# A change to a kernel

A Trainium2 kernel in raw Bass for eight cores. Each change is traced through the code before it is run; then its result is given, and at the end why.

## The inputs

The reference program's inputs, by name, type and shape, before any split over the cores:

~~~text
x: float32 [2, 256, 512]
ctx_4096: float32 [2, 512, 512]
L0_xattn_x1_scale: float32 [1]
L0_xattn_x1_zp: float32 [1]
L0_xattn_x2_scale: float32 [1]
L0_xattn_x2_zp: float32 [1]
L0_ffn_gate_w: float32 [1376, 512]
L0_ffn_up_w: float32 [1376, 512]
L0_ffn_down_w: float32 [512, 1376]
L0_ffn_gate_scale: float32 []
L0_ffn_up_scale: float32 []
L0_ffn_down_scale: float32 []
L1_xattn_Wq: float32 [512, 4096]
L1_xattn_Wk: float32 [512, 512]
L1_xattn_Wv: float32 [512, 512]
L1_xattn_Wo: float32 [4096, 512]
L1_ffn_gate_w: float32 [512, 8]
L1_ffn_expert_w: float32 [8, 512, 512]
L2_xattn_Wq: float32 [512, 4096]
L2_xattn_Wk: float32 [512, 1024]
L2_xattn_Wv: float32 [512, 1024]
L2_xattn_Wo: float32 [4096, 512]
L2_xattn_q_norm_w: float32 [128]
L2_xattn_k_norm_w: float32 [128]
L2_ffn_w1: int32 [5504, 64]
L2_ffn_s1: float32 [11008]
L2_ffn_w2: int32 [5504, 64]
L2_ffn_s2: float32 [11008]
L2_ffn_w3: int32 [5504, 64]
L2_ffn_s3: float32 [11008]
L3_xattn_Wq: float32 [512, 512]
L3_xattn_bq: float32 [512]
L3_xattn_Wk: float32 [512, 512]
L3_xattn_bk: float32 [512]
L3_ffn_router_weight: float32 [64, 512]
L3_ffn_router_bias: float32 [64]
L3_ffn_expert_bias: float32 [64, 512]
~~~

## The kernel

This version passes the check below. Parts that the changes do not touch are left out, as marked.

~~~python
from collections import Counter
from contextlib import ExitStack
import concourse.bass as bass
from concourse import mybir
F32 = mybir.dt.float32
F32R = mybir.dt.float32r
BF16 = mybir.dt.bfloat16
I32 = mybir.dt.int32
ALU = mybir.AluOpType
ACT = mybir.ActivationFunctionType
AX = mybir.AxisListType
CORES = 8
P = 128
B, SQ, D = 2, 256, 512
SC = 512
QUARTERS = CORES // B
OWN = SQ // QUARTERS
KT = D // P
TT = SQ // P
CT = SC // P
KV = SC + SQ
KVT = KV // P
HD = 128
HEADS = 32
KV_HEADS = {2: 4, 4: 8}
GROUPS = 8
PAIR = 2
INTER = 1376
IT = -(-INTER // P)
EXPERTS = 8
ROUTED = 64
GROUP = 64
HALF = GROUP // 2
HT = 12
ROUND = 1.5 * 2.0 ** 23
MID = 128.0
BIG = 3.0e38
MSB = (4, None, ALU.arith_shift_right)
LSB = (28, 28, ALU.logical_shift_left, ALU.arith_shift_right)
def tiles_of(block):
    return TT if block <= 4 else 1
def nibble_of(kind, column):
    return int((kind * HALF + column * INTER) % (2 * GROUP) >= GROUP)
def classes(kind, nibble):
    r = [x for x in range(4) if nibble_of(kind, x) == nibble]
    return slice(r[0], r[1] + 1, r[1] - r[0])
CHUNKS = [("w1", 0), ("w3", 0), ("w1", 1), ("w3", 1), ("w1", 2), ("w3", 2), *[("w2", k) for k in range(4)]]
BUFFERS = 3
SLOT = 2048
POOL_SHARE = {"w_gu": 0.75, "w_dn": 0, "w_o4": 1, "w_xk": 1}
def parts_of(n):
    return 3 if CHUNKS[n][0] == "w2" else 2
def scaled(n):
    return [("DM", n, i) for i in range(parts_of(n))]
def chunk_width(n):
    return 3 * D if CHUNKS[n][0] == "w2" else SLOT
def slot_of(load):
    return load[0]
def array_of(load):
    return load[1]
def width_of(load):
    return {"w_dn": D, "w_gu": SLOT // 2}.get(array_of(load), SLOT)
def piece(step):
    _, load, i, n = step
    size = width_of(load) // n
    share = POOL_SHARE.get(array_of(load), 0.625)
    return i * size, i * size + int(size * share), i * size + size
def lo_parts(step):
    lo, mid, hi = piece(step)
    return int(mid > lo) + int(mid < hi)
def split(load, n=1):
    return [(k, load, i, n) for i in range(n) for k in ("HI", "LO")]
def loaded(slot, array, row):
    load = (slot, array, row)
    return [("W", load), *split(load)]
def adds(step):
# ... lines 77 to 109 left out
    if k == "X":
        return {"exp": 1}
    if k == "R":
        return {"rinv": 1, "p_ready": 1}
    if k in ("T", "KT"):
        return {"t_full": 2, "t_done": 2, "hi": 2}
# ... lines 116 to 133 left out
    def __init__(self):
        self.value = Counter(g_done=2, t_done=2)
    def at(self, sem, more=0):
        return self.value[sem] + more
    def any(self, sem, more=0):
        return self.value[sem] + more > 0
    def even(self, sem, more=0):
        return (self.value[sem] + more) % 2
    def passed(self, step):
        self.value.update(adds(step))
def followed(block, jobs):
    out = []
    for tt in range(tiles_of(block)):
        out += [*jobs[tt], ("bn", block, tt)]
    return out + [("xn", block, tt) for tt in range(tiles_of(block))]
def turned(block):
    return [("xnT", tt) for tt in range(tiles_of(block))]
def start_steps():
    return [("start",), *followed(0, [[]] * TT), ("scale",), *[("xqT", tt) for tt in range(TT)], ("quantise",),
            *loaded("A", "w_gu", 0), ("sums",), *followed(1, [[("qmm", tt)] for tt in range(TT)]),
            ("W", ("dn0", "w_dn", 0)), ("W", ("B", "w_gu", 1))]
def ffn_steps():
    def gu(i):
        return [*loaded("AB"[i % 2], "w_gu", i)] if i < IT else []
    def dn(i):
        return [*loaded(f"dn{i % 2}", "w_dn", i)] if i < IT else []
# ... lines 160 to 170 left out
def attention1_steps():
    units = 8 * GROUPS
    per_kv = units // KV_HEADS[2]
    def brought(load, n):
        parts = split(load, n)
        return [[("W", load), *parts[0:2]], *[parts[i:i + 2] for i in range(2, 2 * n, 2)]]
# ... lines 177 to 180 left out
    for u in range(units - 2):
        j, r = divmod(u, 8)
        more = j + 1 < GROUPS
        out += [("S", u + 2), ("T", u), ("X", u + 2)]
        if r == 0 and j:
            out += [("PV", 2 * j - 1)]
        if r == 1 and j:
            out += [("Wo", 2)]
        if r == 2 and j:
            out += [("Wo", 3)]
        if r == 3 and more:
            out += [("q", j + 1, 0)]
        if u % per_kv in (per_kv - 6, per_kv - 4) and per_kv < u < units - per_kv:
            out += [("K", u // per_kv + 1, (u % per_kv - per_kv + 6) // 2)]
        if u == 0:
# ... lines 196 to 200 left out
        if r == 7:
            out += [("Wo", 1)]
        if r == 2 and j:
            pieces = brought(("B", "w_o2", j), 4)
        if r == 6 and j + 2 < GROUPS:
            pieces = brought(("A", "w_q2", j + 2), 4)
        if r == 6 and j + 2 == GROUPS:
            pieces = brought(("A", "w_ex", 0), 4)
        out += [*(pieces.pop(0) if pieces else []), ("R", u + 2)]
    return out + [("W", ("B", "w_ex", 1)), ("W", ("A", "w_ex", 2)), ("T", units - 2), ("Wo", 0), ("T", units - 1), ("Wo", 1), ("PV", 2 * GROUPS - 1),
                  *followed(3, [[("Wo", 2)], [("Wo", 3)]])]
def experts_steps():
    loads = [("AB"[e % 2], "w_ex", e) for e in range(EXPERTS)] + [("A", "w_v4", 0)]
    keys = ("C", "w_k4", 0)
    out = [("begin",), *turned(3), *split(loads[1], 2), *[("E", 0, tt) for tt in range(TT)], *[("gate", tt) for tt in range(TT)]]
    for e in range(EXPERTS - 1):
        out += [("W", loads[n]) for n in (e + 3,) if n < len(loads)]
        out += [("EX", e, tt) for tt in range(TT)] + split(loads[e + 2], 2)
        out += [("E", e + 1, tt) for tt in range(TT)]
        out += [*([("W", keys)] if e == 0 else []), *(split(keys, 4)[2 * e - 2:2 * e] if e else [])]
    return out + followed(4, [[("EX", EXPERTS - 1, tt)] for tt in range(TT)])
# ... lines 222 to 224 left out
    def queries(g):
        return ("B" if g == 0 else "A" if g % 2 else "Q", "w_q4", g)
    def of_queries(g):
        return [("W", queries(g))] if g < n_kv else []
    def of_output(g):
        return split(("B", "w_o4", g), 2)
    def weights(slot, array, g):
        return [("W", (slot, array, g))] if g < n_kv else []
    def of(k, g):
        return [(k, g)] if g < n_kv else []
    def fill(g):
        if g >= half:
            return []
        return [("KN", m, 1) for m in range(2 * g + 2, 2 * g + 4)] if g < 2 else [("V", m, 1) for m in range(3 * g - 6, 3 * g - 3)]
    def scores(g):
        return [[[(k, u)] if g < n_kv else [] for k in "SXR"] for u in (2 * g, 2 * g + 1)]
    second_k = ("C", "w_k4", 1)
    (s0, x0, r0), (s1, x1, r1) = scores(0)
    out = [("begin",), ("KN", 0, 0), ("W", queries(0)), ("KN", 1, 0), *turned(4),
           ("KN", 2, 0), ("KN", 3, 0), *[("V", m, 0) for m in range(CT)], *[("KN", m, 0) for m in range(CT, KVT)],
           ("W", queries(1)), ("W", second_k), ("QT", 0), ("W", ("B", "w_o4", 0)), ("KT", 0), ("V", CT, 0), *split(second_k, 2), ("W", ("C", "w_v4", 1)),
           ("V", CT + 1, 0), ("W", queries(2)),
           ("QN", 0), *s0, *s1, *x0, *r0, *x1, *r1,
           ("KN", 0, 1), ("KT", 1), ("KN", 1, 1), ("QT", 1), ("W", queries(3))]
    second = split(("C", "w_v4", 1), 2)
    plain = n_kv - 2
    for g in range(n_kv):
        (s0, x0, r0), (s1, x1, r1) = scores(g + 1)
        b = of_output(g) if g < plain else []
        keys = split(("C", "w_xk", 0), 2)
        brought = {half - 1: [("PK", 0), ("SC", 0), ("PK", 1), ("SC", 1)], half + 1: [("PK", 2), ("SC", 2), ("W", ("E", "w_o4", n_kv - 1)), ("PK", 3)],
                   half + 2: [("SC", 3), ("PK", 4)]}.get(g, [])
        if g == n_kv - 1:
            out += [("T", 2 * g), ("DM", 2, 0), ("Wp", g - 1), ("T", 2 * g + 1), ("DM", 2, 1), ("SC", 4), ("PK", 5), ("ck", 1),
                    ("PP", g), ("DS", 3), ("PK", 6), ("DM", 3, 0), ("ck", 2), ("DM", 3, 1), ("SC", 5), ("fold4",)]
            continue
        out += [("T", 2 * g), *of("QN", g + 1), *s0, ("T", 2 * g + 1), *s1, *x0, *x1, *(scaled(g - half - 1) if g > half else []), *r0, *r1,
                *([("Wo", g - 1)] if g else []), *of("KT", g + 2), *(second[2:] if g == 2 else []), *b, *([("W", ("B", "w_o4", g + 1))] if g < plain else []),
                *([("DS", g - half)] if g >= half else []),
                *of("QT", g + 2), *of_queries(g + 4), *(keys[2 * (g - half):2 * (g - half) + 2] if g >= half else []),
                *([("ck", 0)] if g == half + 2 else []),
                *([("W", ("C", "w_xk", 0))] if g == 2 else []), ("PV" if g < plain else "PP", g), *brought, *fill(g), *(second[0:2] if g == 1 else [])]
    return out + followed(5, [[]]) + [("ck", 3)]
def ffn2_steps():
    queries, rows = ("R", "w_xq", 0), ("Q", "ctx_rows", 0)
    def dequantised(n):
        return [("DS", n), *scaled(n)]
    out = [("begin",), ("xT", 5), *dequantised(4), ("SC", 6), ("PK", 7), *dequantised(5), ("SC", 7), ("PK", 8), ("GT", 0),
           *dequantised(6), ("SC", 8), ("PK", 9), *dequantised(7), ("SC", 9), ("GT", 1), ("W", queries), ("W", rows),
           *dequantised(8), *dequantised(9), ("GT", 2), *[("D2", kind) for kind in range(4)]]
    return out + followed(6, [[("fold",)]])
def cross_steps():
    return [("begin",), ("xT", 6), ("cq",), ("cs",), ("ct",), *followed(7, [[("cpv",)]])]
def router_steps():
    return [("begin",), ("xT", 7), ("rl",), ("choose",), ("rx",), ("rt",), ("rm",)]
def blocks_of_steps(blocks):
    return [start_steps(), ffn_steps(), attention1_steps(), experts_steps(), attention2_steps(), ffn2_steps(),
            cross_steps(), router_steps()][:blocks]
def build_program(nc, ins, out, blocks=8):
    ctx = ExitStack()
    with ctx:
        sems = {}
        def sem(name):
            if name not in sems:
                sems[name] = ctx.enter_context(nc.semaphore(name))
            return sems[name]
        def sb(scope, name, shape, dt=F32):
            return scope.enter_context(nc.sbuf_tensor(name, shape, dt))
        def pair(scope, name, shape):
            return (sb(scope, name + "_hi", shape, F32R), sb(scope, name + "_lo", shape, F32R))
        X = sb(ctx, "X", [P, TT, D])
        H = pair(ctx, "H", [P, KT, KV])
        raw = {s: sb(ctx, "raw_" + s, [P, SLOT]) for s in "AB"}
        w = {"B": pair(ctx, "w_B", [P, SLOT])}
        ident = sb(ctx, "ident", [P, P])
        both = sb(ctx, "both", [P, P])
        ones = sb(ctx, "ones", [P, 2])
        ones_bf = sb(ctx, "ones_bf", [P, P], BF16)
        neg_half = sb(ctx, "neg_half", [P, 8])
        small = sb(ctx, "small", [P, 7])
        moments = sb(ctx, "moments", [P, TT, 6])
        mean_var = sb(ctx, "mean_var", [P, TT, 2])
        var = sb(ctx, "var", [P, TT])
        rstd = sb(ctx, "rstd", [P, TT])
        qk_w = sb(ctx, "qk_w", [P, 3])
        eps = sb(ctx, "eps", [P, 1])
        bias_c = sb(ctx, "bias_c", [P, 2, KT])
        gate_raw = sb(ctx, "gate_raw", [P, KT, EXPERTS])
        gate_w = pair(ctx, "gate_w", [P, KT, EXPERTS])
        top = sb(ctx, "top", [P, 4])
        nbias = sb(ctx, "nbias", [P, 4])
        rsum = sb(ctx, "rsum", [P, 4])
        rinv = sb(ctx, "rinv", [P, 4])
        with ExitStack() as scope:
            for s in "AC":
                w[s] = pair(scope, "w_" + s, [P, SLOT])
        with ExitStack() as scope:
            raw["Q"] = sb(scope, "raw_Q", [P, SLOT])
            raw["R"] = sb(scope, "raw_R", [P, SLOT])
        with ExitStack() as scope:
            sb(scope, "under_ffn1", [P, 4 * SLOT])
            raw["C"] = sb(scope, "raw_C", [P, SLOT])
            xn = sb(scope, "xn", [P, TT, D])
            ctx_raw = sb(scope, "ctx_raw", [P, CT, D])
            ctxT_raw = sb(scope, "ctxT_raw", [P, KT, SC])
            ctx_q = sb(scope, "ctx_q", [P, CT, D], BF16)
            xq_T = sb(scope, "xq_T", [P, KT, TT * P], BF16)
            derived = sb(scope, "derived", [P, 8])
            cz = sb(scope, "cz", [P, D])
            row_bias = sb(scope, "row_bias", [P, TT])
            q_tmp = sb(scope, "q_tmp", [P, D])
            inner = [pair(scope, f"inner{i}", [P, TT * P]) for i in range(2)]
            gated = sb(scope, "gated", [P, TT * P])
            silu = sb(scope, "silu", [P, TT * P])
            for i in range(2):
                raw[f"dn{i}"] = sb(scope, f"raw_dn{i}", [P, D])
                w[f"dn{i}"] = pair(scope, f"w_dn{i}", [P, D])
        with ExitStack() as scope:
            sb(scope, "under_attention1", [P, 4 * SLOT])
            OX = pair(scope, "OX", [P, 2, PAIR * SQ])
            PT = [pair(scope, f"PT{i}", [P, KVT, PAIR * SQ]) for i in range(2)]
            VX = pair(scope, "VX", [P, KVT, D])
            KX = [pair(scope, f"KX{i}", [P, KV]) for i in range(2)]
            QX = pair(scope, "QX", [P, 2, PAIR * SQ])
            prob = [sb(scope, f"prob{i}", [P, KV]) for i in range(2)]
        with ExitStack() as scope:
            sb(scope, "under_experts", [P, 5 * SLOT + TT * D])
            WIDE = EXPERTS + 6
            padded = sb(scope, "padded", [P, TT, WIDE])
            top8 = sb(scope, "top8", [P, TT, 8])
            left = sb(scope, "left", [P, TT, WIDE])
            chosen = sb(scope, "chosen", [P, TT, EXPERTS])
            ntop = sb(scope, "ntop", [P, TT])
            e_exp = sb(scope, "e_exp", [P, TT, EXPERTS])
            e_sum = sb(scope, "e_sum", [P, TT])
            e_inv = sb(scope, "e_inv", [P, TT])
            e_w = sb(scope, "e_w", [P, TT, EXPERTS])
        OWN4 = 4 * OWN
        with ExitStack() as scope:
            sb(scope, "under_attention2", [P, 5 * SLOT])
            XO = sb(scope, "XO", [P, KT, OWN])
            sb(scope, "beside_XO", [P, KT, OWN])
            PT4 = pair(scope, "PT4", [P, KVT, OWN4])
            VX4_0 = pair(scope, "VX4_0", [P, KVT, D])
            k_nat = [sb(scope, f"k_nat{i}", [P, KVT, 4, HD]) for i in range(2)]
            VX4 = [VX4_0, pair(scope, "VX4_1", [P, KVT, D])]
            KX4 = pair(scope, "KX4", [P, KV])
            OX4 = sb(scope, "OX4", [P, 4, 2 * OWN], F32R)
            QX4 = pair(scope, "QX4", [P, OWN4])
            prob4 = [sb(scope, f"prob4{i}", [P, KV]) for i in range(2)]
            k_ss = [sb(scope, f"k_ss{i}", [P, 4]) for i in range(2)]
            k_r = [sb(scope, f"k_r{i}", [P, 4]) for i in range(2)]
            OXP = sb(scope, "OXP", [P, 4, 2 * OWN])
            q_sq = sb(scope, "q_sq", [P, OWN4])
            qvar = sb(scope, "qvar", [P, 2])
            rq = [sb(scope, f"rq{i}", [P, 2]) for i in range(2)]
        with ExitStack() as scope:
# ... lines 382 to 386 left out
            KC = sb(scope, "KC", [P, KT, SC])
# ... lines 388 to 395 left out
            XP = sb(scope, "XP", [P, KT, OWN])
            silu2 = [sb(scope, f"silu2{i}", [P, 4, OWN]) for i in range(2)]
            XC = sb(scope, "XC", [P, KT, OWN])
            QC = sb(scope, "QC", [P, KT, P])
            stat_c = sb(scope, "stat_c", [P, 4])
            prob_c = sb(scope, "prob_c", [P, SC])
            PC = sb(scope, "PC", [P, CT * P])
            XR = sb(scope, "XR", [P, KT * P])
# ... lines 404 to 416 left out
        banks = ctx.enter_context(nc.psum_tensor("banks", [P, 8, 512], F32))
        flat = banks[:, :, :].rearrange("p b n -> p (b n)")
        S = [flat[:, 1024 * i:1024 * i + KV] for i in range(2)]
        Y = [banks[:, i, :] for i in range(4)]
        T = [banks[:, 4 + i, :] for i in range(2)]
        G = [banks[:, 6 + i, :] for i in range(2)]
        GU2 = [[Y[2], Y[3]], [Y[0], Y[1]]]
        SPAN = {0: (0, SC), 1: (SC, KV)}
        def latents(h, kt, tt):
            return h[:, kt, SC + tt * P:SC + tt * P + P]
        def latents_all(h, tt):
            return h[:, :, SC + tt * P:SC + tt * P + P]
        def f32(ap):
            return ap.bitcast(F32)
        def hi_half(stacked):
            return stacked[:, :, 0:OWN]
        def lo_half(stacked):
            return stacked[:, :, OWN:2 * OWN]
        def both_halves(ap):
            return ap.rearrange("p k (s n) -> p k s n", s=2)
        def two_copies(ap):
            return ap.unsqueeze(1).to_broadcast([P, 2, OWN])
        def twice(ap):
            return ap.unsqueeze(2).to_broadcast([P, ap.shape[1], 2, OWN])
        small_names = {n: i for i, n in enumerate(("s1", "z1", "s2", "z2", "gate", "up", "down"))}
        def sc(name):
            i = small_names[name]
            return small[:, i:i + 1]
        def probs(block, u):
            return (prob if block == 2 else prob4)[u % 2]
        def turned_probs(block, u, part, half):
            if block == 2:
                return PT[u // 4 % 2][part][:, 3 * half:3 * half + 3, (u % 4) * P:(u % 4) * P + P]
            return PT4[part][:, 3 * half:3 * half + 3, (u % 2) * P:(u % 2) * P + P]
        def values(block, m, chunk, part):
            return (VX if block <= 2 else VX4[chunk])[part][:, m, :]
        def pairs_of(bank):
            return bank.rearrange("p (t w n) -> p t w n", w=2, n=OWN)
        def walk(c, do):
            for block, steps in enumerate(blocks_of_steps(blocks)):
                for s in steps:
                    do(s, block)
                    c.passed(s)
        block = ctx.enter_context(nc.Block())
        @block.sync
        def _(sp):
            c = Counts()
            def do(step, block):
                k = step[0]
                if k == "start":
                    sp.dma_start(small[:, :], ins["small"]).then_inc(sem("dma_small"), 16)
                    sp.dma_start(X[:, :, :], ins["x"].rearrange("(t p) d -> p t d", p=P)).then_inc(sem("dma_x"), 16)
                    sp.dma_start(ctx_raw[:, :, :], ins["ctx"].rearrange("(t p) d -> p t d", p=P)).then_inc(sem("dma_ctx"), 16)
                elif k == "context":
                    sp.dma_start(ctxT_raw[:, :, :], ins["ctxT"]).then_inc(sem("dma_ctxT"), 16)
                    sp.dma_start(gate_raw[:, :, :], ins["gate_w"]).then_inc(sem("dma_gate"), 16)
                    sp.dma_start(qk_w[:, 0:2], ins["qk_norm"]).then_inc(sem("dma_qk"), 16)
                elif k == "W":
                    slot, dram, i = step[1]
                    if block == 5:
                        sp.wait_ge(sem("i_full"), c.at("i_full"))
                    if slot == "C" and block == 3:
                        sp.wait_ge(sem("g_full"), c.at("g_full"))
                    if block == 4 and slot != "C":
                        sp.wait_ge(sem("g_full"), c.at("g_full"))
                    if slot == "E":
# ... lines 483 to 487 left out
                elif k in ("PK", "SC"):
# ... lines 489 to 500 left out
                    else:
                        m = 3 * D if which == "w2" else SLOT
                        sp.dma_start(scales[n % 2][:, 0:m], ins["scale_" + which][ch]).then_inc(sem(f"dma_scale{n % 2}"), 16)
                elif k == "begin" and block == 4:
                    sp.dma_start(bias_c[:, :, :], ins["b_cross"]).then_inc(sem("dma_bc"), 16)
                elif k == "begin" and block == 5:
                    sp.wait_ge(sem("xn"), c.at("xn"))
                    sp.dma_start(r_raw[:, :, :], ins["router_w"]).then_inc(sem("dma_r"), 16)
# ... lines 509 to 515 left out
        def _(pe):
            c = Counts()
            def mm3(o, a, b, start, stop):
                nc.tensor.matmul(o, a[0], b[0], start=start, stop=False)
                nc.tensor.matmul(o, a[0], b[1], start=False, stop=False)
                return nc.tensor.matmul(o, a[1], b[0], start=False, stop=stop)
            def stacked2(o, a, b, start, stop):
                nc.tensor.matmul(o, a, b[0], start=start, stop=False)
                return nc.tensor.matmul(o, a, b[1], start=False, stop=stop)
            def folded(o, a):
                return nc.tensor.matmul(o, a, both[:, 0:OWN], start=True, stop=True)
            keys_done, queries_done = {}, {}
            keys_turned, turned_at, heads_out, summed, dequantised, landed = {}, {}, {}, {}, {}, {}
            def over(pair_, f):
                return tuple(f(t) for t in pair_)
            def bank_g():
                pe.wait_ge(sem("g_done"), c.at("g_done", -1))
                return G[c.even("g_full")]
            def bank_t(more=0):
                pe.wait_ge(sem("t_done"), c.at("t_done", more - 1))
                return T[c.even("t_full", more)]
            def weights(slot):
                pe.wait_ge(sem("lo_" + slot), c.at("lo_" + slot))
                return w[slot]
            def do(step, block):
                k = step[0]
                if k in ("xnT", "xqT", "xT"):
                    tt = 0 if k == "xT" else step[1]
                    if block == 0 and tt == 0:
                        pe.wait_ge(sem("const"), 1)
                    pe.wait_ge(sem("xn"), c.at("xn", tt + 1 - tiles_of(block)))
# ... lines 547 to 590 left out
                elif k in ("V", "KN"):
                    _, m_, chunk = step
                    w_ = weights("C" if k == "KN" or chunk else "B" if block <= 2 else "A")
                    if m_ == 0:
                        pe.wait_ge(sem("ctx_lo"), KT)
                    if m_ == CT and k == "V" and chunk == 0:
                        pe.wait_ge(sem("t_done"), c.at("t_done"))
                    g = bank_g()
# ... lines 599 to 604 left out
                elif k == "K":
                    _, g_, n = step
                    w_ = weights("C")
                    lo, hi = SPAN[n]
                    if n == 1 and g_ == 0:
                        pe.wait_ge(sem("t_done"), c.at("t_done"))
                    g = bank_g()
# ... lines 612 to 658 left out
                elif k == "S":
# ... lines 660 to 672 left out
                    if u >= 2:
                        pe.wait_ge(sem("exp"), c.at("exp", -1 if block == 2 else 0))
                    s = S[u % 2]
                    for lo, hi in SPAN.values():
# ... lines 677 to 690 left out
                elif k in ("PV", "PP"):
# ... lines 692 to 702 left out
                    m.then_inc(sem("g_full"), 1)
                elif k == "Wo" and block == 2:
                    half, tt = divmod(step[1], 2)
                    w_ = weights("B")
# ... lines 707 to 714 left out
                elif k == "Wo":
# ... lines 716 to 718 left out
                    for h in range(4):
                        for part in range(2):
                            m = nc.tensor.matmul(g, OX4[:, h, :], w_[part][:, h * D:h * D + D], start=h + part == 0,
                                                 stop=h == 3 and part == 1)
                    m.then_inc(sem("g_full"), 1)
                elif k == "Wp":
# ... lines 725 to 777 left out
                elif k == "D2":
# ... lines 779 to 781 left out
                    for m_ in range(3):
                        m = nc.tensor.matmul(Y[0], inT[:, 3 * kind + m_, :], dq[6 + kind][:, m_ * D:m_ * D + D],
                                             start=kind + m_ == 0, stop=kind == 3 and m_ == 2)
                    m.then_inc(sem("d_full"), 1)
                elif k == "ck":
# ... lines 787 to 799 left out
                            m = nc.tensor.matmul(g[:, dt * P:dt * P + P], raw["R"][:, kt * D + dt * P:kt * D + dt * P + P],
                                                 two_copies(XC[:, kt, :]), start=kt == 0, stop=kt == KT - 1)
# ... lines 802 to 836 left out
            def units_ahead(block, u, units):
                if block == 2:
                    return min(1, units - 1 - u)
                return 1 - u % 2
            walk(c, do)
        @block.scalar
        def _(act):
            c = Counts()
            copy = nc.scalar.activation
            def do(step, block):
# ... lines 847 to 890 left out
                elif k == "xnT":
                    tt = step[1]
                    act.wait_ge(sem("t_full"), c.at("t_full", 1))
                    src = T[c.even("t_full")].rearrange("p (k n) -> p k n", k=KT)
                    if block == 4 and tt == 0:
                        copy(XO[:, :, :], src[:, :, 0:OWN], ACT.Copy)
                    copy(latents_all(H[0], tt), src, ACT.Copy).then_inc(sem("hi"), 1)
# ... lines 898 to 947 left out
                elif k == "X":
# ... lines 949 to 951 left out
                    copy(probs(block, u)[:, :], S[u % 2], ACT.Exp, bias=nbias[:, u % 4:u % 4 + 1], scale=scale,
                         accum_out=rsum[:, u % 4:u % 4 + 1]).then_inc(sem("exp"), 1)
                elif k == "T":
                    u = step[1]
# ... lines 956 to 959 left out
                elif k == "PV":
# ... lines 961 to 964 left out
                    else:
                        copy(hi_half(OX4), g[:, 0:OWN4].rearrange("p (h n) -> p h n", n=OWN), ACT.Copy).then_inc(sem("hi"), 1)
                elif k == "gate" and step[1] == TT - 1:
                    act.wait_ge(sem("e_bias"), 1)
                    for tt in range(TT):
# ... lines 970 to 984 left out
            walk(c, do)
        @block.vector
        def _(dve):
            c = Counts()
            chained = [0]
            brought = {}
            def chain(instruction):
                chained[0] += 1
                instruction.then_inc(sem("dve"), 1)
                dve.wait_ge(sem("dve"), chained[0])
            ts, tt_, stt = nc.vector.tensor_scalar, nc.vector.tensor_tensor, nc.vector.scalar_tensor_tensor
            def split_lo(dst, src, hi_, done, more=1):
                dve.wait_ge(sem("hi"), c.at("hi", more))
                tt_(dst, src, f32(hi_), ALU.subtract).then_inc(sem(done), 1)
            def rounded(dst, src, last):
                chain(ts(src, src, 0.0, 255.0, ALU.max, ALU.min))
                last(ts(dst, src, ROUND, ROUND + MID, ALU.add, ALU.subtract))
            def do(step, block):
                k = step[0]
                if k == "start":
# ... lines 1005 to 1007 left out
                    d = derived
                    nc.vector.reciprocal(d[:, 0:1], sc("s1"))
                    nc.vector.reciprocal(d[:, 1:2], sc("s2"))
                    ts(d[:, 2:3], sc("z1"), -1.0, MID, ALU.mult, ALU.add)
                    ts(d[:, 3:4], sc("z2"), -1.0, MID, ALU.mult, ALU.add)
# ... lines 1013 to 1015 left out
                elif k == "bn":
# ... lines 1017 to 1025 left out
                    x = G[c.even("g_full", -1)] if n == 5 else X[:, tt, :]
                    chain(nc.vector.bn_stats(moments[:, tt, :], x))
                    chain(nc.vector.bn_aggr(mean_var[:, tt, :], moments[:, tt, :]))
                    ts(var[:, tt:tt + 1], mean_var[:, tt, 1:2], 1e-5, None, ALU.add).then_inc(sem("var"), 1)
                    if n == 5:
                        nc.vector.tensor_copy(X[:, 0, :], x).then_inc(sem("g_done"), 1)
                elif k == "xn":
                    _, n, tt = step
# ... lines 1034 to 1052 left out
                elif k == "begin":
# ... lines 1054 to 1056 left out
                    if block == 3:
                        chain(nc.vector.memset(padded[:, :, 0:6], BIG))
                elif k == "xnT":
                    tt = step[1]
# ... lines 1061 to 1066 left out
                    dve.wait_ge(sem("rowsum"), 1)
                    chain(ts(row_bias[:, :], Y[2][:, 0:2 * TT:2], derived[:, 3:4], derived[:, 5:6], ALU.mult, ALU.add))
                elif k == "qmm":
                    tt = step[1]
                    dve.wait_ge(sem("g_full"), c.at("g_full", 1))
                    stt(q_tmp[:, :], G[c.even("g_full")], row_bias[:, tt:tt + 1], cz[:, :], ALU.add, ALU.add)\
                        .then_inc(sem("g_done"), 1)
                    dve.wait_ge(sem("g_done"), c.at("g_done", 1))
                    chain(stt(X[:, tt, :], q_tmp[:, :], derived[:, 4:5], X[:, tt, :], ALU.mult, ALU.add))
                elif k == "GU":
                    if c.any("inner"):
                        dve.wait_ge(sem("inner"), c.at("inner"))
                    dve.wait_ge(sem("silu"), c.at("silu", 1))
                    stt(gated[:, :], G[c.even("g_full")][:, SQ:2 * SQ], sc("up"), silu[:, :], ALU.mult, ALU.mult)\
                        .then_inc(sem("g_done"), 1)
                elif k == "GT":
                    i = step[1]
                    dve.wait_ge(sem("silu"), c.at("silu", 1))
                    tt_(both_halves(inT[:, 4 * i:4 * i + 4, :]), twice(silu2[i % 2][:, :, :]), pairs_of(GU2[i % 2][1]), ALU.mult)\
                        .then_inc(sem("i_done"), 1)
                elif k == "Yadd":
                    tt = step[1]
                    dve.wait_ge(sem("y_full"), c.at("y_full", tt + 1 - TT))
                    chain(stt(X[:, tt, :], Y[tt], sc("down"), X[:, tt, :], ALU.mult, ALU.add))
                elif k == "K":
                    _, g_, n = step
                    lo, hi = SPAN[n]
                    split_lo(KX[g_ % 2][1][:, lo:hi], G[c.even("g_full")][:, 0:hi - lo], KX[g_ % 2][0][:, lo:hi], "g_done")
                elif k == "KN":
                    _, m_, chunk = step
                    dve.wait_ge(sem("k_r"), c.at("k_r", 1))
                    tt_(k_nat[chunk][:, m_, :, :], G[c.even("g_full")].rearrange("p (h d) -> p h d", d=HD),
                        k_r[m_ % 2][:, :].unsqueeze(2).to_broadcast([P, 4, HD]), ALU.mult).then_inc(sem("g_done"), 1)
                elif k == "KT":
                    for half in range(2):
                        hi_, lo_ = (t[:, 3 * P * half:3 * P * half + 3 * P] for t in KX4)
                        dve.wait_ge(sem("hi"), c.at("hi", half + 1))
                        stt(lo_, T[c.even("t_full", half)][:, 0:3 * P], qk_w[:, 2:3], f32(hi_), ALU.mult, ALU.subtract)\
                            .then_inc(sem("t_done"), 1)
                elif k == "LO":
                    slot, (_, at, end) = slot_of(step[1]), piece(step)
                    if at < end:
                        dve.wait_ge(sem("hi_" + slot), c.at("hi_" + slot))
                        tt_(w[slot][1][:, at:end], raw[slot][:, at:end], f32(w[slot][0][:, at:end]), ALU.subtract)\
                            .then_inc(sem("lo_" + slot), 1)
                elif k == "q":
                    half = step[2]
                    dve.wait_ge(sem("hi"), c.at("hi", 1))
                    stt(QX[1][:, half, :], G[c.even("g_full")], HD ** -0.5, f32(QX[0][:, half, :]), ALU.mult, ALU.subtract)\
                        .then_inc(sem("g_done"), 1)
                elif k == "QT":
                    dve.wait_ge(sem("q_sq"), c.at("q_sq", 1))
                    stt(QX4[1][:, :], G[c.even("g_full")][:, 0:OWN4], HD ** -0.5, f32(QX4[0][:, :]), ALU.mult, ALU.subtract)\
                        .then_inc(sem("g_done"), 1)
                elif k == "QN":
                    dve.wait_ge(sem("g_full"), c.at("g_full", 1))
                    ts(qvar[:, :], G[c.even("g_full")][:, 0:2], 1.0 / HD, 1e-6, ALU.mult, ALU.add).then_inc(sem("g_done"), 1)
                elif k == "V":
                    _, m_, chunk = step
                    split_lo(values(block, m_, chunk, 1), G[c.even("g_full")], values(block, m_, chunk, 0), "g_done")
                elif k == "S":
                    u = step[1]
                    dve.wait_ge(sem("s_full"), c.at("s_full", 1))
                    nc.vector.reduce_max(top[:, u % 4:u % 4 + 1], S[u % 2], AX.X).then_inc(sem("s_max"), 1)
                    dve.wait_ge(sem("s_max"), c.at("s_max", 1))
                    if block == 4 and u % 2 == 0:
                        dve.wait_ge(sem("rq"), c.at("rq"))
                    scale = rq[u // 2 % 2][:, u % 2:u % 2 + 1] if block == 4 else 1.0
                    ts(nbias[:, u % 4:u % 4 + 1], top[:, u % 4:u % 4 + 1], scale, -1.0, ALU.mult, ALU.mult)\
                        .then_inc(sem("bias"), 1)
                elif k == "R":
                    u = step[1]
                    dve.wait_ge(sem("exp"), c.at("exp"))
                    nc.vector.reciprocal(rinv[:, u % 4:u % 4 + 1], rsum[:, u % 4:u % 4 + 1]).then_inc(sem("rinv"), 1)
                elif k == "T":
                    u = step[1]
                    for half in range(2):
                        src = T[c.even("t_full", half)][:, 0:3 * P].rearrange("p (k n) -> p k n", k=3)
                        hi_, lo_ = (turned_probs(block, u, part, half) for part in range(2))
                        split_lo(lo_, src, hi_, "t_done", more=half + 1)
                elif k == "PV":
                    g = G[c.even("g_full")]
                    if block == 2:
                        hi_, lo_ = (t[:, step[1] % 2, :] for t in OX)
                        split_lo(lo_, g, hi_, "g_done")
                    else:
                        split_lo(lo_half(OX4), g[:, 0:OWN4].rearrange("p (h n) -> p h n", n=OWN), hi_half(OX4), "g_done")
                elif k == "Wo" and block == 2:
                    tt = step[1] % 2
                    dve.wait_ge(sem("g_full"), c.at("g_full", 1))
                    dve.wait_ge(sem("g_done"), c.at("g_done"))
                    tt_(X[:, tt, :], G[c.even("g_full")], X[:, tt, :], ALU.add).then_inc(sem("g_done"), 1)
                elif k == "Wo":
                    dve.wait_ge(sem("g_full"), c.at("g_full", 1))
                    if step[1] == 0:
                        g = G[c.even("g_full")]
                        tt_(acc4[0:OWN], g[0:OWN], X[0:OWN, 0, :], ALU.add)
                        nc.vector.tensor_copy(acc4[OWN:2 * OWN], g[OWN:2 * OWN]).then_inc(sem("g_done"), 1)
                    else:
                        dve.wait_ge(sem("g_done"), c.at("g_done"))
                        tt_(acc4, G[c.even("g_full")], acc4, ALU.add).then_inc(sem("g_done"), 1)
                elif k == "PP":
                    dve.wait_ge(sem("g_full"), c.at("g_full", 1))
                    g = G[c.even("g_full")][:, 0:OWN4].rearrange("p (h n) -> p h n", n=OWN)
                    nc.vector.tensor_copy(both_halves(OXP[:, :, :]), twice(g)).then_inc(sem("g_done"), 1)
                elif k == "Wp":
                    dve.wait_ge(sem("g_full"), c.at("g_full", 1))
                    dve.wait_ge(sem("g_done"), c.at("g_done"))
                    tt_(acc4[0:OWN], G[c.even("g_full")][0:OWN], acc4[0:OWN], ALU.add).then_inc(sem("g_done"), 1)
                elif k == "fold":
                    dve.wait_ge(sem("d_full"), c.at("d_full"))
                    x = X[:, 0, :].rearrange("p (d r) -> p r d", r=4)
                    chain(tt_(x, Y[0].rearrange("p (r d) -> p r d", r=4), x, ALU.add))
                elif k == "gate":
                    tt = step[1]
                    dve.wait_ge(sem("g_full"), c.at("g_full", 1))
                    nc.vector.tensor_copy(padded[:, tt, 6:WIDE], G[c.even("g_full")][:, 0:EXPERTS]).then_inc(sem("g_done"), 1)
                    if tt == TT - 1:
                        dve.wait_ge(sem("g_done"), c.at("g_done", 1))
                        for t in range(TT):
                            i_ = nc.vector.max(top8[:, t, :], padded[:, t, :])
                        chain(i_)
                        ts(ntop[:, :], top8[:, :, 6], -1.0, None, ALU.mult).then_inc(sem("e_bias"), 1)
                        for t in range(TT):
                            i_ = nc.vector.match_replace(left[:, t, :], top8[:, t, :], padded[:, t, :], -BIG)
                        chain(i_)
                        dve.wait_ge(sem("e_exp"), TT)
                        chain(ts(chosen[:, :, :], left[:, :, 6:WIDE], -BIG, None, ALU.is_le))
                        chain(tt_(e_exp[:, :, :], e_exp[:, :, :], chosen[:, :, :], ALU.mult))
                        chain(nc.vector.reduce_sum(e_sum[:, :], e_exp[:, :, :], AX.X))
                        chain(nc.vector.reciprocal(e_inv[:, :], e_sum[:, :]))
                        for t in range(TT):
                            i_ = ts(e_w[:, t, :], e_exp[:, t, :], e_inv[:, t:t + 1], None, ALU.mult)
                        chain(i_)
                elif k == "EX":
                    _, e, tt = step
                    dve.wait_ge(sem("e_full"), TT * e + tt + 1)
                    if e:
                        dve.wait_ge(sem("e_done"), TT * (e - 1) + tt + 1)
                    else:
                        dve.wait_ge(sem("g_done"), c.at("g_done"))
                    stt(X[:, tt, :], Y[(TT * e + tt) % 4], e_w[:, tt, e:e + 1], X[:, tt, :], ALU.mult, ALU.add).then_inc(sem("e_done"), 1)
                elif k == "DS":
                    n = step[1]
# ... lines 1211 to 1226 left out
                elif k == "DM":
                    _, n, part = step
                    size = chunk_width(n) // parts_of(n)
                    at = slice(part * size, part * size + size)
                    dve.wait_ge(sem("nib"), c.at("nib"))
                    dve.wait_ge(sem(f"dma_scale{n % 2}"), brought["SC", n])
                    tt_(dq[n][:, at], dq[n][:, at].bitcast(I32), scales[n % 2][:, at], ALU.mult).then_inc(sem("dq"), 1)
                elif k in ("PK", "SC"):
                    dma = f"dma_pk{step[1] % BUFFERS}" if k == "PK" else f"dma_scale{step[1] % 2}"
                    brought[step] = c.at(dma, 16)
                elif k == "ck":
                    dt = step[1]
                    dve.wait_ge(sem("dma_bc"), 16)
                    dve.wait_ge(sem("g_full"), c.at("g_full", 1))
                    ts(KC[:, dt, :], G[c.even("g_full")], bias_c[:, 1, dt:dt + 1], None, ALU.add).then_inc(sem("g_done"), 1)
                elif k == "cq":
                    dve.wait_ge(sem("dma_bc"), 16)
                    dve.wait_ge(sem("g_full"), c.at("g_full", 1))
                    bias = bias_c[:, 0, :].unsqueeze(2).to_broadcast([P, KT, P])
                    tt_(QC[:, :, :], G[c.even("g_full")].rearrange("p (k n) -> p k n", n=P), bias, ALU.add).then_inc(sem("g_done"), 1)
                elif k == "cs":
                    dve.wait_ge(sem("c_full"), 1)
                    chain(nc.vector.reduce_max(stat_c[:, 0:1], Y[1], AX.X))
                    ts(stat_c[:, 1:2], stat_c[:, 0:1], -D ** -0.5, None, ALU.mult).then_inc(sem("c_bias"), 1)
                elif k == "cpv":
                    dve.wait_ge(sem("c_exp"), 1)
                    chain(nc.vector.reciprocal(stat_c[:, 3:4], stat_c[:, 2:3]))
                    dve.wait_ge(sem("g_full"), c.at("g_full", 1))
                    stt(X[:, 0, :], G[c.even("g_full")], stat_c[:, 3:4], X[:, 0, :], ALU.mult, ALU.add).then_inc(sem("g_done"), 1)
                elif k == "rl":
                    dve.wait_ge(sem("dma_rb"), 16)
                    dve.wait_ge(sem("g_full"), c.at("g_full", 1))
                    tt_(r_log[:, :], G[c.even("g_full")][:, 0:ROUTED], r_bias[:, :], ALU.add).then_inc(sem("g_done"), 1)
                elif k == "choose":
                    dve.wait_ge(sem("g_done"), c.at("g_done"))
                    chain(nc.vector.reduce_max(r_stat[:, 0:1], r_log[:, :], AX.X))
                    ts(r_stat[:, 1:2], r_stat[:, 0:1], -1.0, None, ALU.mult).then_inc(sem("r_bias"), 1)
                    dve.wait_ge(sem("r_exp"), 1)
                    chain(nc.vector.reciprocal(r_stat[:, 3:4], r_stat[:, 2:3]))
                    chain(ts(r_sc[:, :], r_exp[:, :], r_stat[:, 3:4], None, ALU.mult))
                    chain(nc.vector.max(r_top[:, :], r_sc[:, :]))
                    chain(nc.vector.match_replace(r_left[:, :], r_top[:, :], r_sc[:, :], -1.0))
                    stt(r_dense[:, :], r_left[:, :], 0.0, r_sc[:, :], ALU.is_lt, ALU.mult).then_inc(sem("r_dense"), 1)
                    chain(nc.vector.reduce_sum(r_stat[:, 4:5], r_top[:, :], AX.X))
                elif k == "rx":
                    chain(stt(X[:, 0, :], xn[:, 0, :], r_stat[:, 4:5], X[:, 0, :], ALU.mult, ALU.add))
                elif k == "rm":
                    dve.wait_ge(sem("g_full"), c.at("g_full", 1))
                    tt_(X[:, 0, :], G[c.even("g_full")], X[:, 0, :], ALU.add).then_inc(sem("g_done"), 1)
            walk(c, do)
            dve.wait_ge(sem("g_done"), c.at("g_done"))
        @block.gpsimd
        def _(pool):
            c = Counts()
            def hi_part(dst, src):
                return nc.gpsimd.tensor_scalar(dst, src, 1.0, 1.0, ALU.mult, ALU.mult)
            def lo_part(dst, src, hi_):
                return nc.gpsimd.tensor_tensor(dst, src, f32(hi_), ALU.subtract)
            def split(parts, src, own, done):
                hi_part(parts[0], src).then_inc(sem(own), 1)
                split_count[0] += 1
                pool.wait_ge(sem(own), split_count[0])
                lo_part(parts[1], src, parts[0]).then_inc(sem(done), 1)
            split_count = [0]
            def do(step, block):
                k = step[0]
                if k == "start":
                    nc.gpsimd.memset(neg_half[:, :], -0.5)
                    nc.gpsimd.memset(ones_bf[:, :], 1.0)
                    nc.gpsimd.memset(ones[:, :], 1.0)
                    nc.gpsimd.memset(eps[:, :], 1e-6)
                    nc.gpsimd.memset(ident[:, :], 0.0).then_inc(sem("blank"), 1)
                    pool.wait_ge(sem("blank"), 1)
                    nc.gpsimd.affine_select(out=ident[:, :], in_=ident[:, :], compare_op=ALU.not_equal, fill=1.0, base=0,
                                            pattern=[[-1, P]], channel_multiplier=1).then_inc(sem("const"), 1)
                    pool.wait_ge(sem("const"), 1)
                    for half in (slice(0, OWN), slice(OWN, 2 * OWN)):
                        i_ = nc.gpsimd.tensor_tensor(both[:, half], ident[:, 0:OWN], ident[:, OWN:2 * OWN], ALU.add)
                    i_.then_inc(sem("folds"), 1)
                elif k == "bn":
                    tt = step[2]
                    pool.wait_ge(sem("var"), c.at("var", 1))
                    nc.gpsimd.tensor_tensor(rstd[:, tt:tt + 1], var[:, tt:tt + 1], neg_half[:, 0:1], ALU.pow)\
                        .then_inc(sem("rstd"), 1)
                elif k == "lows":
                    kt = step[1]
                    pool.wait_ge(sem("ctx_hi"), kt + 1)
                    lo_part(H[1][:, kt, 0:SC], ctxT_raw[:, kt, :], H[0][:, kt, 0:SC]).then_inc(sem("ctx_lo"), 1)
                elif k == "gate_split":
                    pool.wait_ge(sem("dma_gate"), 16)
                    split((gate_w[0][:, :, :], gate_w[1][:, :, :]), gate_raw[:, :, :], "pool", "gate_split")
                elif k == "LO":
                    slot, (at, end, _) = slot_of(step[1]), piece(step)
                    if at < end:
                        pool.wait_ge(sem("hi_" + slot), c.at("hi_" + slot))
                        lo_part(w[slot][1][:, at:end], raw[slot][:, at:end], w[slot][0][:, at:end]).then_inc(sem("lo_" + slot), 1)
                elif k == "GU":
                    i = step[1]
                    pool.wait_ge(sem("hi"), c.at("hi", 1))
                    lo_part(inner[i % 2][1][:, :], gated[:, :], inner[i % 2][0][:, :]).then_inc(sem("inner"), 1)
                elif k == "R":
                    u = step[1]
                    pool.wait_ge(sem("rinv"), c.at("rinv", 1))
                    p = probs(block, u)
                    nc.gpsimd.tensor_scalar(p[:, :], p[:, :], rinv[:, u % 4:u % 4 + 1], 1.0, ALU.mult, ALU.mult)\
                        .then_inc(sem("p_ready"), 1)
            walk(c, do)
def kernel(**inputs):
    import numpy as np
    from concourse import bacc as _bacc
    from concourse import mybir as _mybir
    from concourse.bass_utils import run_bass_kernel_spmd as _run
    v = {k: np.asarray(a) for k, a in inputs.items()}
    def tiled(w):
        return w.reshape(-1, P, w.shape[-1]).transpose(1, 0, 2).reshape(P, -1)
    def columns(w, n):
        return np.stack([tiled(w[:, at:at + n]) for at in range(0, w.shape[1], n)])
    def padded_rows(w, n):
        return np.concatenate([w, np.zeros((n - w.shape[0], *w.shape[1:]), w.dtype)])
    gate_t, up_t = (padded_rows(v[f"L0_ffn_{x}_w"], IT * P).T for x in ("gate", "up"))
    both = np.stack([gate_t.reshape(KT, P, IT, P), up_t.reshape(KT, P, IT, P)])
    down_t = padded_rows(v["L0_ffn_down_w"].T, IT * P)
    hidden = np.array([(kind + 4 * (4 * m + i)) * HALF + s for kind in range(4) for m in range(3) for i in range(4)
                       for s in range(HALF)])
    real = np.minimum(hidden, INTER)
    def packed_up(i):
        p = padded_rows(v[f"L2_ffn_w{i}"].reshape(INTER, 2, 2, GROUP), INTER + 1)[real]
        return p.transpose(2, 3, 1, 0).reshape(P, 2, 3, D).transpose(2, 0, 1, 3).reshape(3, P, -1)
    def scales_up(i):
        s = padded_rows(v[f"L2_ffn_s{i}"].reshape(INTER, 2, 2, 2), INTER + 1)[real]
        s = np.repeat(s.transpose(2, 1, 3, 0).reshape(2, KT, -1), GROUP, axis=0)
        return s.reshape(P, KT, 3, D).transpose(2, 0, 1, 3).reshape(3, P, -1)
    d = np.arange(D).reshape(-1, 4).T.reshape(-1)
    flat = d[None, :] * INTER + real[:, None]
    inside = (hidden < INTER)[:, None]
    def kinds(a, at, end):
        a = np.concatenate([a.reshape(-1), np.zeros(1, a.dtype)])[np.where(inside, at, end)]
        return a.reshape(4, 3, P, D).transpose(0, 2, 1, 3).reshape(4, P, -1)
    small = [v[f"L0_xattn_{x}"] for x in ("x1_scale", "x1_zp", "x2_scale", "x2_zp")]
    small += [v[f"L0_ffn_{x}_scale"] for x in ("gate", "up", "down")]
    shared = {
        "small": np.broadcast_to(np.stack([a.reshape(()) for a in small]), (P, 7)),
        "w_gu": both.transpose(3, 2, 1, 0, 4).reshape(IT, P, -1),
        "w_dn": down_t.reshape(IT, P, D),
        "qk_norm": np.stack([v["L2_xattn_q_norm_w"], v["L2_xattn_k_norm_w"]], axis=1),
        "gate_w": tiled(v["L1_ffn_gate_w"]).reshape(P, KT, EXPERTS),
        "w_ex": np.stack([tiled(e) for e in v["L1_ffn_expert_w"]]),
        "packed_w1": packed_up(1), "packed_w3": packed_up(3),
        "scale_w1": scales_up(1), "scale_w3": scales_up(3),
        "packed_w2": kinds(v["L2_ffn_w2"], flat // (2 * GROUP) * GROUP + flat % GROUP, v["L2_ffn_w2"].size),
        "scale_w2": kinds(v["L2_ffn_s2"], flat // GROUP, v["L2_ffn_s2"].size),
        "w_xq": tiled(v["L3_xattn_Wq"].T)[None], "w_xk": tiled(v["L3_xattn_Wk"].T)[None],
        "b_cross": np.stack([v[f"L3_xattn_b{x}"].reshape(KT, P).T for x in "qk"], axis=1),
        "router_w": tiled(v["L3_ffn_router_weight"].T).reshape(P, KT, ROUTED),
        "router_b": np.broadcast_to(v["L3_ffn_router_bias"], (P, ROUTED)),
        "expert_b": v["L3_ffn_expert_bias"],
    }
    for n, layer in ((2, 1), (4, 2)):
        for x in "qkv":
            shared[f"w_{x}{n}"] = columns(v[f"L{layer}_xattn_W{x}"], 4 * HD)
        shared[f"w_o{n}"] = np.stack([tiled(o) for o in v[f"L{layer}_xattn_Wo"].reshape(GROUPS, 4 * HD, D)])
    shared = {k: np.ascontiguousarray(a) for k, a in shared.items()}
    in_maps = []
    by_batch = []
    for b in range(B):
        c4 = v["ctx_4096"][b]
        by_batch.append({"ctx": np.ascontiguousarray(c4), "ctx_rows": np.ascontiguousarray(tiled(c4)[None]),
                         "ctxT": np.ascontiguousarray(c4.T.reshape(KT, P, SC).transpose(1, 0, 2))})
    for core in range(CORES):
        b, quarter = divmod(core, QUARTERS)
        x = np.ascontiguousarray(np.roll(v["x"][b], -quarter * OWN, axis=0))
        in_maps.append({"in_" + k: a for k, a in {**shared, **by_batch[b], "x": x}.items()})
    nc = _bacc.Bacc("TRN2", target_bir_lowering=False, num_devices=1)
    ins = {k[3:]: nc.dram_tensor(k, a.shape, _mybir.dt.from_np(a.dtype), kind="ExternalInput").ap() for k, a in in_maps[0].items()}
    out = nc.dram_tensor("out", (OWN, D), F32, kind="ExternalOutput").ap()
# ... lines 1402 to 1405 left out
~~~

## The check

Each version is built for the chip and then run in the instruction-level simulator with its race detector on. The run must end, and the outputs must be finite and agree with the reference within bounds. A version can fail by a data race, a semaphore race, a deadlock, NaN or inf, wrong values, a read of memory that it has not written, or a refusal by the build. The simulator fills memory that was never written with NaN and refuses most reads of bytes that still belong to an earlier tile.

## Change 1, to the kernel above

~~~diff
--- before.py
+++ after.py
@@ -308,6 +308,7 @@
         rstd = sb(ctx, "rstd", [P, TT])
         qk_w = sb(ctx, "qk_w", [P, 3])
         eps = sb(ctx, "eps", [P, 1])
+        neg_one = sb(ctx, "neg_one", [P, 1])
         bias_c = sb(ctx, "bias_c", [P, 2, KT])
         gate_raw = sb(ctx, "gate_raw", [P, KT, EXPERTS])
         gate_w = pair(ctx, "gate_w", [P, KT, EXPERTS])
@@ -1134,10 +1135,6 @@
                     scale = rq[u // 2 % 2][:, u % 2:u % 2 + 1] if block == 4 else 1.0
                     ts(nbias[:, u % 4:u % 4 + 1], top[:, u % 4:u % 4 + 1], scale, -1.0, ALU.mult, ALU.mult)\
                         .then_inc(sem("bias"), 1)
-                elif k == "R":
-                    u = step[1]
-                    dve.wait_ge(sem("exp"), c.at("exp"))
-                    nc.vector.reciprocal(rinv[:, u % 4:u % 4 + 1], rsum[:, u % 4:u % 4 + 1]).then_inc(sem("rinv"), 1)
                 elif k == "T":
                     u = step[1]
                     for half in range(2):
@@ -1294,6 +1291,7 @@
                     nc.gpsimd.memset(neg_half[:, :], -0.5)
                     nc.gpsimd.memset(ones_bf[:, :], 1.0)
                     nc.gpsimd.memset(ones[:, :], 1.0)
+                    nc.gpsimd.memset(neg_one[:, :], -1.0)
                     nc.gpsimd.memset(eps[:, :], 1e-6)
                     nc.gpsimd.memset(ident[:, :], 0.0).then_inc(sem("blank"), 1)
                     pool.wait_ge(sem("blank"), 1)
@@ -1326,6 +1324,8 @@
                     lo_part(inner[i % 2][1][:, :], gated[:, :], inner[i % 2][0][:, :]).then_inc(sem("inner"), 1)
                 elif k == "R":
                     u = step[1]
+                    pool.wait_ge(sem("exp"), c.at("exp") - (1 if block == 4 and u % 2 == 0 else 0))
+                    nc.gpsimd.tensor_tensor(rinv[:, u % 4:u % 4 + 1], rsum[:, u % 4:u % 4 + 1], neg_one[:, :], ALU.pow).then_inc(sem("rinv"), 1)
                     pool.wait_ge(sem("rinv"), c.at("rinv", 1))
                     p = probs(block, u)
                     nc.gpsimd.tensor_scalar(p[:, :], p[:, :], rinv[:, u % 4:u % 4 + 1], 1.0, ALU.mult, ALU.mult)\
~~~

### Trace

1. Hunks in order.
 - A new SBUF tensor `neg_one`, [P, 1] F32, in the outer scope.
 - The Vector branch for "R" is removed: its wait on `exp`, and the reciprocal from `rsum` into `rinv` that increments `rinv`.
 - GpSimd gets a memset of `neg_one` to -1.0 in "start".
 - GpSimd's "R" gets a wait on `exp` at `c.at("exp") - (1 if block == 4 and u % 2 == 0 else 0)`, then a `pow` of `rsum` column u%4 by `neg_one` into `rinv` column u%4, which increments `rinv`. The old wait on `rinv` and the scaling of `probs(block, u)` follow.

2. Space and operands. `neg_one` adds 4 bytes per partition (perhaps padded), so no sum is needed. All three operands of the new instruction are SBUF F32 [P, 1], so the rule that GpSimd has no PSUM access is respected. The form matches the "bn" step's `tensor_tensor(rstd..., var..., neg_half..., ALU.pow)` on the same engine. rsum^-1 is the reciprocal, and rsum is a sum of exponentials, so it is positive.

3. Who writes `neg_one` before its first read? The memset is in "start" on GpSimd. It and the later `pow` both cover all 128 partitions one to one, so each Q7 core reads what it wrote itself. Between them lie the waits on `blank` and `const` and all of blocks 0 and 1. The memset of `ident` is issued after it and increments `blank`. This closes by the wait on `blank`.

4. Count of `rinv`. "R" adds {"rinv": 1, "p_ready": 1}. Formerly Vector gave the one `rinv`; now GpSimd's `pow` gives it, and `pool.wait_ge(sem("rinv"), c.at("rinv", 1))` waits for that increment. The producer precedes the wait in the same stream, so there is no deadlock and the scalar operand has landed before the multiplication.

5. Waits lost on Vector: `exp` at each "R". Does anything on Vector still need it? S(u) writes `nbias` column u%4, last read by X(u-4). Vector first waits on `s_full` for S(u), and for u >= 2 TensorE issues S(u) only after `pe.wait_ge(sem("exp"), c.at("exp", -1 if block == 2 else 0))`. In block 2 the loop emits S(u+2), T(u), X(u+2), so at S(u+2) the exps of units up to u+1 are counted; less one leaves X(u), two units newer than the column's last reader. The chain through `s_full` covers `nbias`.

6. Block 2 in GpSimd's new wait. Each printed trip is S(u+2), T(u), X(u+2), ..., R(u+2). For u=0, at R(2) the count includes X(2), and nothing is subtracted. A middle trip, u=30, gives R(32) after X(32), counted whole. Last trip u=61: R(63) after X(63). The prologue of attention1_steps is left out, but without a subtraction the wait covers every X that precedes its R. The wait holds here.

7. Block 4, main loop. For g the order is `*x0, *x1, ..., *r0, *r1` with units 2g+2 and 2g+3. Let E be the count before x0. At r0 the count is E+2 and u is even, so the wait is E+1, exactly X(2g+2). At r1 it is E+2, exactly X(2g+3). With g=0: R(2), R(3); with g=3: R(8), R(9). The subtraction suits this order.

8. Block 4, prologue. The line is `("QN", 0), *s0, *s1, *x0, *r0, *x1, *r1`. Here R(0) comes before X(1). With E before x0, the count at R(0) is E+1. u=0 is even and block is 4, so the wait is E+1-1 = E. Is E already met without X(0)? E is the total of block 2's exps (64 if each of the 64 units is counted once), all older than X(0). So the wait names no part of block 4's X(0).

9. Does another wait order GpSimd behind X(0)? GpSimd's last printed work before R(0) is the "LO" of `second_k`, which waits on `hi_C`; that step precedes `("W", ("C", "w_v4", 1))`, QN and S(0). QN and S have no branch on GpSimd. The only later wait is on `rinv`, which GpSimd itself increments. The Vector wait on `exp` that used to stand behind `rinv` is gone.

10. Consequence. ScalarE's `copy(probs(block, u)..., ACT.Exp, ..., accum_out=rsum[:, u % 4:u % 4 + 1])` writes `prob4[0]` and `rsum` column 0. GpSimd's `pow` reads `rsum` column 0, and its `tensor_scalar` reads and rewrites `prob4[0]`, with nothing ordering either after X(0). R(1) waits E+2 and is correct, but comes too late for unit 0.

11. Ranking. The unordered pair exists on every schedule and lies on shared SBUF bytes. Stale sums, wrong values, or reads of unwritten bytes of `prob4[0]` would be its consequences. The forecast is that the race detector reports the access of unit 0 in block 4 first.

Verdict before the run: it fails with a data race (chance of passing: 3 in 100).

### Result

The version read memory that it had not written, or went out of bounds.

~~~text
RuntimeError: Attempt to read data for sbuf tensor prob40 (id: 106) accessed memory that's potentially conflicting with
  - prob1 (line 292, 
~~~

## Trying a fix

Steps 8 to 10 found it: `R(0)` of block 4 waits one count short of `X(0)`. `prob40` (id: 106) is `prob4[0]`; `prob1` (line 292) is an older tensor on those bytes; the message is cut there. Only the prologue's even unit must not subtract.

~~~diff
--- before.py
+++ after.py
@@ -1325,5 +1325,5 @@
                 elif k == "R":
                     u = step[1]
-                    pool.wait_ge(sem("exp"), c.at("exp") - (1 if block == 4 and u % 2 == 0 else 0))
+                    pool.wait_ge(sem("exp"), c.at("exp") - (1 if block == 4 and u > 0 and u % 2 == 0 else 0))
                     nc.gpsimd.tensor_tensor(rinv[:, u % 4:u % 4 + 1], rsum[:, u % 4:u % 4 + 1], neg_one[:, :], ALU.pow).then_inc(sem("rinv"), 1)
                     pool.wait_ge(sem("rinv"), c.at("rinv", 1))
~~~

With u = 0 the wait becomes E+1, exactly `X(0)`, already issued by ScalarE in the walk's order, so no deadlock arises. Later even units keep E+1 and odd ones E+2. `rsum` and `rinv` columns are reused four units on, behind `p_ready`, the transposes and ScalarE's "T" copies. The remaining risk is a left-out line that leaned on Vector's old `exp` wait. Chance of passing: 88 in 100.

The patched version passed the check.

The patched version passed, so the one-count shortfall at u = 0 is the fault this check met; it was not run on a chip. The patch cures it and keeps the move of the reciprocal to GpSimd and the looser wait for later even units. The pass shows no fault from Vector's lost `exp` wait under this check; what the forecast says of left-out lines remains a guess.

## Why change 1 failed

A wait on a running total must count the write it guards, unless something else orders that write first. The code decides this: before the change Vector waited for all of `c.at("exp")` and passed the order on through `rinv`. The Trainium skill's overview says engines synchronise only through semaphores, so a chip could be harmed too: the old contents of `prob4[0]` could be scaled before the exponentials land. Not run on a chip.

The trace in hindsight. Steps 8 to 10 reached the cause, and their counts hold. The error is in step 11, which forecast that "the race detector reports the access of unit 0 in block 4 first" although the same step had already listed reads of unwritten bytes of `prob4[0]` among the consequences.

What went unchecked is which check trips when the read comes before the first write. The code shows `prob` and `prob4` allocated in separate `ExitStack` scopes, after `under_attention1` and `under_attention2`, so their bytes may be reused. The stated check refuses most reads of bytes that still belong to an earlier tile. No step asked who held those bytes at that moment; that question pointed to a refused read rather than to a reported pair of accesses. The patched version passed with the count corrected for u = 0 alone, which bears out step 7's account of the main loop.

To carry over. When a semaphore wait is loosened by a parity rule fitted to the main loop, recount it in the prologue; if the missing write is the buffer's first in reused memory, the read may be refused for another tensor's bytes before any race report.
